# A change to a kernel

A Trainium2 kernel in raw Bass. Each change is traced through the code before it is run; then its result is given, and at the end why.

## The inputs

From the reference program:

~~~python
kernel_name = 'mk_metaformer_d1_conv_nchw256_r4_5e6be4'
~~~

The reference program's inputs, by name, type and shape:

~~~text
x: float32 [8, 64, 16, 16]
L0_conv_w_qkv: float32 [192, 64]
L0_conv_w_dw: float32 [192, 1, 5, 5]
L0_conv_w_pw: float32 [24, 8, 8]
L0_conv_w_proj: float32 [64, 128]
L0_conv_bn_gamma: float32 [64]
L0_conv_bn_beta: float32 [64]
L0_conv_bn_mean: float32 [64]
L0_conv_bn_var: float32 [64]
L0_ffn_Wg: float32 [64, 8]
L0_ffn_bg: float32 [8]
L0_ffn_W1: float32 [8, 64, 256]
L0_ffn_b1: float32 [8, 256]
L0_ffn_W2: float32 [8, 256, 64]
L0_ffn_b2: float32 [8, 64]
~~~

## The kernel

This version passes the check below. Parts that the changes do not touch are left out, as marked.

~~~python
from contextlib import ExitStack
import concourse.bass as bass
from concourse import mybir
import numpy as np
F32 = mybir.dt.float32
F32R = mybir.dt.float32r
ALU = mybir.AluOpType
ACT = mybir.ActivationFunctionType
AX = mybir.AxisListType
B, C, H, W = 8, 64, 16, 16
N = H * W
G, I = 24, 8
QKV = G * I
DY = DX = 5
PAD = DY // 2
HEADS = 16
HD = HEADS * I
HH = HD // 2
KW = HH + 1
NW = HD + HEADS
E, HID, KC = 8, 256, 2
PAIRS = B // 2
PARTS = 2
OF_PART = PAIRS // PARTS
TILES = 4
PT = TILES * 128
LN_C_EPS, LN_T_EPS, BN_EPS, ATT_EPS = 1e-6, 1e-5, 1e-5, 1e-15
C_HEAD = 0
# ... lines 29 to 49 stand in the diff
        def sb(name, shape, dt=F32):
            return ctx.enter_context(nc.sbuf_tensor(name, shape, dt))
        def sem(name):
            return ctx.enter_context(nc.semaphore(name))
        X = sb("X", [128, 4 * N])
# ... lines 55 to 62 stand in the diff
        WARM = sb("WARM", [128, 128])
        WP = sb("WP", [128, C])
        VEC = sb("VEC", [128, 4 * C + E])
# ... lines 66 to 70 left out
        INV = sb("INV", [128, 2, C])
        BIAS = sb("BIAS", [128, C])
        HALF = sb("HALF", [128, C])
        EULER = sb("EULER", [128, 16])
# ... lines 75 to 87 stand in the diff
        VAR1 = sb("VAR1", [128, 4, 16])
        DEV1 = sb("DEV1", [128, 16])
# ... lines 90 to 96 stand in the diff
        KR = sb("KR", [128, PAIRS, 4, HD])
        VM = sb("VM", [128, PAIRS, 2, 4, 2, KW])
        KV = sb("KV", [128, 2, 2, NW])
        DEN = sb("DEN", [128, 2, TILES, HEADS])
        SM = sb("SM", [128, PAIRS, 2, TILES])
        XS = sb("XS", [128, PAIRS, PT], F32R)
# ... lines 103 to 118 stand in the diff
        X2 = late(8, 2, C)
        XC2 = late(2, TILES, C)
        XHL = late(2, TILES, 2, C)
# ... lines 122 to 128 stand in the diff
                else hidden_more[:, slot - IN_MS, :]
        WH = W1[:, 0:2 * PT].rearrange("p (k t) -> p k t", k=2)
        outs = XP[:, :].rearrange("p (s n) -> p s n", s=PAIRS)
        PAR = CST[:, C_PAR:C_PAR + 2]
        PS = ctx.enter_context(nc.psum_tensor("PS", [128, 8, 512], F32))
# ... lines 134 to 146 stand in the diff
        TOKEN_BANK = 5
        GATE_BANKS = 1, 4
        QUAD = 4
        WEIGHTED, ADDED_BY_POOL = 6, 4
        x_in, dw_in = [sem("x_in_0"), sem("x_in_1")], sem("dw_in")
        cst_in, sel_in, pw_in, wq_in = sem("cst_in"), sem("sel_in"), sem("pw_in"), sem("wq_in")
        ones_made, ident_made, centre_made = sem("ones_made"), sem("ident_made"), sem("centre_made")
        vec_in, w1_in, w2_in = sem("vec_in"), sem("w1_in"), sem("w2_in")
# ... lines 155 to 174 stand in the diff
        a_filled, a_read = ([sem(f"a_{k}{s}") for s in range(PAIRS)] for k in ("filled", "read"))
        b_filled, b_read = ([sem(f"b_{k}{s}") for s in range(PAIRS)] for k in ("filled", "read"))
        A_KV, A_NUM, A_ATTT, A_XT = 1, 2, 3, 4
        B_QT, B_NUM, B_PROJ = 1, 2, 3
        gate_ready, gate_read = sem("gate_ready"), sem("gate_read")
        gap_ready, exp_ready, wdn_ready = sem("gap_ready"), sem("exp_ready"), sem("wdn_ready")
        turned, wt_read, tokens_read, wt_out = sem("turned"), sem("wt_read"), sem("tokens_read"), sem("wt_out")
        wb_in = [[sem(f"wb_in_{slot}{ep}") for ep in range(E // 2)] for slot in range(2)]
        h_ready, gelu_done, w2_done, y_read = sem("h_ready"), sem("gelu_done"), sem("w2_done"), sem("y_read")
        out_ready, stored, added = sem("out_ready"), sem("stored"), sem("added")
        wh_in, weighted, biased = sem("wh_in"), sem("weighted"), sem("biased")
        v_chain = sem("v_chain")
        def in_token_order(k, first, last):
            pixels = slice(first, last)
            return (XP[:, 512 * k:512 * k + 512].rearrange("p (r q t) -> p r q t", q=4, r=4)[:, pixels],
                    X[:, 512 * k:512 * k + 512].rearrange("p (t q r) -> p r q t", q=4, r=4)[:, pixels])
        def pixel(j, rows):
# ... lines 192 to 219 stand in the diff
        def _(sp):
            sp.dma_start(X[:, 0:2 * N], x[:, 0:2 * N]).then_inc(x_in[0], 16)
            sp.dma_start(X[:, 2 * N:4 * N], x[:, 2 * N:4 * N]).then_inc(x_in[1], 16)
            for h in range(2):
                sp.dma_start(WQ[C * h:C * h + C, :], w_qkv).then_inc(wq_in, 16)
            sp.dma_start(PW[:, :, :].rearrange("p g o -> p (g o)"),
                         w_pw.unsqueeze(0).broadcast_to([W, I, QKV])).then_inc(pw_in, 16)
            sp.dma_start(CST[:, :], consts).then_inc(cst_in, 16)
            sp.dma_start(VEC[:, :], vectors.unsqueeze(0).broadcast_to([128, 4 * C + E])).then_inc(vec_in, 16)
            sp.dma_start(WP[:, :], w_proj).then_inc(wp_in, 16)
# ... lines 230 to 242 left out
            def spread_weights(s):
# ... lines 244 to 246 left out
                for first, last in parts:
                    for b in range(2):
# ... lines 249 to 251 left out
                        i.then_inc(wb_in[s % 2][first], 16)
            def spread_over_hidden():
                sp.wait_ge(w_low, 3)
                for k in range(2):
                    sp.dma_start(WH[:, k, :].rearrange("p (b n) -> p b n", b=2),
                                 spread[PAIRS - 1].rearrange("(b e) n -> e b n", b=2)[WEIGHTED + k].unsqueeze(0)
                                 .broadcast_to([128, 2, N])).then_inc(wh_in, 16)
# ... lines 259 to 272 left out
            sp.wait_ge(stored, 16 * PAIRS)
        @block.gpsimd
        def _(pool):
            pool.memset(WARM[:, :], 0.0).then_inc(warm_set, 1)
            pool.memset(IDT[:, :], 1.0).then_inc(ones_made, 1)
# ... lines 278 to 287 left out
                               fill=1.0 - 1.0 / C, base=0, channel_multiplier=-1).then_inc(centre_made, 1)
            pool.memset(EPS1[:, :], LN_C_EPS).then_inc(pads_set, 1)
            pool.memset(HALF[:, :], -0.5).then_inc(pads_set, 1)
# ... lines 291 to 296 stand in the diff
                pool.tensor_copy(*in_token_order(k, 2 - k, 3 - k)).then_inc(xp_p, 1)
# ... lines 298 to 312 stand in the diff
            def exponential(part):
                tiles = SOFTMAX_PARTS[part]
# ... lines 315 to 324 left out
            for e in range(ADDED_BY_POOL):
                pool.wait_ge(y_read, E * s + e + 1)
                if e >= 1:
                    pool.wait_ge(added, e)
# ... lines 329 to 399 stand in the diff
                    act.wait_ge(b_filled[s - 2], B_NUM)
                for b in range(2):
                    i = act.activation(
                        QT[:, s % 2, b, :].rearrange("p (y q r) -> p r q y", q=4, r=4),
                        PS[:, CHAIN_BANK[s] + 1, :].rearrange("p (r q b y) -> p b r q y", r=4, q=4, b=2)[:, b],
                        ACT.Relu)
                i.then_inc(b_read[s], 1)
            def copy_attt(s):
# ... lines 408 to 410 left out
                act.activation(ATTT[:, s % 2, :], PS[:, CHAIN_BANK[s], :], ACT.Copy).then_inc(a_read[s], 1)
            def square_xc(s):
# ... lines 413 to 415 left out
                act.activation(SQ2[:, s % 2, :, 0:C], XC2[:, s % 2], ACT.Square, scale=C ** -0.5).then_inc(sq2_ready, 1)
            def copy_xs(s):
                act.wait_ge(a_filled[s], A_XT)
                act.activation(XS[:, s, :], PS[:, CHAIN_BANK[s], :], ACT.Copy).then_inc(a_read[s], 1)
            def read_tokens(s):
# ... lines 421 to 424 left out
                act.activation(outs[:, s, :], PS[:, TOKEN_BANK, 0:N], ACT.Copy).then_inc(tokens_read, 1)
            def gelu(s, e):
                for k in range(KC * e, KC * e + KC):
                    n = KC * E * s + k
                    act.wait_ge(h_ready, n + 1)
                    if n >= HRING:
# ... lines 431 to 448 stand in the diff
            square_xc(0)
            copy_attt(1)
# ... lines 451 to 478 left out
        def _(dve):
            chain = [0]
            def link(i):
# ... lines 482 to 489 stand in the diff
            def statistics(k):
                for jp in (2 * k, 2 * k + 1):
                    dve.wait_ge(tokens_up, jp + 1)
                    for n in range(4):
# ... lines 494 to 503 stand in the diff
            dve.wait_ge(stats_done, 2)
            dve.tensor_tensor(VAR1[:, 0, :], STATS[:, :, 1], STATS[:, :, 4], ALU.subtract)
            link(dve.tensor_tensor(VAR1[:, 1, :], STATS[:, :, 2], STATS[:, :, 5], ALU.add))
            link(dve.scalar_tensor_tensor(out=VAR1[:, 2, :], in0=VAR1[:, 0, :], scalar=0.25, in1=VAR1[:, 0, :],
                                          op0=ALU.mult, op1=ALU.mult))
            dve.scalar_tensor_tensor(out=VAR1[:, 3, :], in0=VAR1[:, 1, :], scalar=1.0 / C, in1=VAR1[:, 2, :],
                                     op0=ALU.mult, op1=ALU.add).then_inc(var_ready, 1)
# ... lines 511 to 515 left out
            link(dve.scalar_tensor_tensor(out=NWT[:, 2, :], in0=NWT[:, 1, :], scalar=-0.5, in1=NWT[:, 0, :],
                                          op0=ALU.mult, op1=ALU.mult))
            dve.scalar_tensor_tensor(out=R1[:, :, :].rearrange("p j h -> p (j h)"), in0=NWT[:, 2, :], scalar=1.5,
                                     in1=NWT[:, 0, :], op0=ALU.add, op1=ALU.mult).then_inc(r1_ready, 1)
            dve.wait_ge(r1_ready, 1)
            def scale_qkv(j):
# ... lines 522 to 583 stand in the diff
                    dve.wait_ge(b_filled[s - 2], B_NUM)
                kv = PS[:, CHAIN_BANK[s], 0:2 * KW].rearrange("p (b v) -> p b v", b=2)
                own = CST[:, C_HEAD:C_HEAD + HEADS].unsqueeze(1)
                for half in range(2):
                    rows, heads = slice(HH * half, HH * half + HH), slice(8 * half, 8 * half + 8)
# ... lines 589 to 591 left out
                dve.tensor_tensor(KV[:, s % 2, :, HD:NW], kv[:, :, HH:KW].broadcast_to([128, 2, HEADS]),
                                  own.broadcast_to([128, 2, HEADS]), ALU.mult).then_inc(a_read[s], 1)
# ... lines 594 to 617 left out
            def whole(s):
                dve.tensor_tensor(X2[:, 2 * s:2 * s + 2].rearrange("p h b c -> p b h c"),
                                  projected(s)[:, 0].rearrange("p (b h) c -> p b h c", b=2),
                                  XB[:, 0, TILES * s:TILES * s + TILES, :].rearrange("p (b h) c -> p b h c", b=2),
                                  ALU.add).then_inc(b_read[s], 1)
            def variance(s):
                dve.wait_ge(sq2_ready, s + 1)
                dve.tensor_reduce(SM[:, s, 0, :], SQ2[:, s % 2], AX.X, ALU.add).then_inc(v2_ready, 1)
            def scale(s):
# ... lines 627 to 630 left out
                dve.tensor_tensor(XHL[:, s % 2, :, 0, :].bitcast(F32R), XC2[:, s % 2],
                                  SM[:, s, 1, :].unsqueeze(2).broadcast_to([128, TILES, C]), ALU.mult).then_inc(hi_ready, 1)
# ... lines 633 to 639 left out
            def read_gates(part):
# ... lines 641 to 644 left out
                of = PS[:, GATE_BANKS[part], 0:2 * E * count].rearrange("p (t k e) -> p k t e", k=2, e=E)
                link(dve.tensor_tensor(logits, of[:, 0], VEC[:, 4 * C:4 * C + E].unsqueeze(1)
                                       .broadcast_to([128, count, E]), ALU.add))
                dve.tensor_tensor(logits, of[:, 1], logits, ALU.add).then_inc(gate_read, 1)
                dve.wait_ge(gate_read, part + 1)
            def gaps(part):
# ... lines 651 to 654 left out
                dve.tensor_tensor(GAP[:, 0, tiles], LARGEST[:, tiles, 1], LARGEST[:, tiles, 0],
                                  ALU.subtract).then_inc(gap_ready, 1)
# ... lines 657 to 666 left out
            def softmax(part):
                tiles, pairs = SOFTMAX_PARTS[part], slice(OF_PART * part, OF_PART * (part + 1))
# ... lines 669 to 682 left out
            def combine(s, ep):
# ... lines 684 to 692 left out
                def weigh(e):
                    bank, at, end = y_part(s, e)
# ... lines 695 to 716 left out
            def add_biases():
                s = PAIRS - 1
                dve.wait_ge(tokens_read, PAIRS)
                for first in (0, 2):
                    dve.wait_ge(wb_in[s % 2][first], 32 * (s // 2 + 1))
# ... lines 722 to 728 left out
            def weigh_last(e):
# ... lines 730 to 735 left out
                bank, at, end = y_part(s, e)
# ... lines 737 to 739 left out
            def finish():
                s = PAIRS - 1
                dve.wait_ge(added, ADDED_BY_POOL)
                for e in range(ADDED_BY_POOL, WEIGHTED):
                    dve.wait_ge(y_read, E * s + e + 1)
                    link(dve.tensor_tensor(outs[:, s, :], outs[:, s, :], WY[:, e % 4, :], ALU.add))
                dve.wait_ge(w2_done, E * PAIRS)
                bank, at, end = y_part(s, WEIGHTED)
                dve.tensor_tensor(outs[:, s, :], PS[:, bank, at:end], outs[:, s, :], ALU.add).then_inc(out_ready, 1)
# ... lines 749 to 761 stand in the diff
            attend(0)
            read_kv(2)
# ... lines 764 to 808 left out
        def _(pe):
            def mm(bank, cols, lhsT, rhs, start, stop, parts=128):
                return pe.matmul(PS[0:parts, bank, cols[0]:cols[1]], lhsT, rhs, start=start, stop=stop)
# ... lines 812 to 825 left out
            def turn_tokens(k):
                pe.wait_ge(xp_v, k + 1)
                for j in range(4 * k, 4 * k + 4):
# ... lines 829 to 832 left out
                    i = pe.transpose(PS[:, STATS_BANKS[j // 2], 128 * (j % 2):128 * (j % 2) + 128],
                                     pixel(j, slice(0, 128)), IDT[:, :])
                    if j % 2 == 1:
                        i.then_inc(tokens_up, 1)
            def centre_weights():
# ... lines 838 to 850 stand in the diff
                    for h in (0, 1) if j % 2 == 0 else (1, 0):
                        rows = slice(C * h, C * h + C)
                        i = mm(QKV_BANKS[jp][h], (QKV * (j % 2), QKV * (j % 2) + QKV),
                               pixel(j, rows), WQC[rows, :], True, True)
                i.then_inc(qkv_ready, 1)
            pe.wait_ge(ident_made, 1)
            turn_tokens(0)
# ... lines 858 to 912 stand in the diff
                        i = pe.matmul(PS[rows, CHAIN_BANK[s], 0:2 * KW], KR[:, s, r, rows],
# ... lines 914 to 919 stand in the diff
            def num(s):
                pe.wait_ge(a_read[s], A_KV)
                pe.wait_ge(b_read[s], B_QT)
                for t in range(TILES):
                    i = mm(CHAIN_BANK[s] + t // 2, (NW * (t % 2), NW * (t % 2) + NW),
# ... lines 925 to 934 left out
            def proj(s):
                pe.wait_ge(a_read[s], A_ATTT)
                pe.wait_ge(wps_ready, 1)
# ... lines 938 to 947 left out
            def gate(part):
                pairs = range(OF_PART * part, OF_PART * (part + 1))
# ... lines 950 to 954 left out
                for s in pairs:
                    for t in range(TILES):
                        at = 2 * E * (TILES * (s - pairs[0]) + t)
# ... lines 958 to 960 left out
            def tokens(s):
                if s == 0:
                    pe.wait_ge(b_read[PAIRS - 1], B_PROJ)
# ... lines 964 to 990 left out
            def second_layer(s, e):
                pe.wait_ge(gelu_done, KC * (E * s + e) + KC)
                bank, at, end = y_part(s, e)
                if s == PAIRS - 1:
                    if bank in Y_BANKS:
                        pe.wait_ge(y_read, E * s - 4 + 2 * Y_BANKS.index(bank))
                    elif bank == TOKEN_BANK:
                        pe.wait_ge(tokens_read, PAIRS)
                    else:
                        pe.wait_ge(gelu_done, KC * E * PAIRS - 4 + LAST_Y_BANKS.index(bank) - 4 + 1)
# ... lines 1001 to 1013 left out
                for k, b in ((0, 0), (0, 1), (1, 1), (1, 0)):
                    i = pe.matmul(PS[C * b:C * b + C, bank, at:end],
# ... lines 1016 to 1028 stand in the diff
            attt(0)
            qt(2)
            qt(3)
# ... lines 1032 to 1081 left out
def kernel(x, L0_conv_w_qkv, L0_conv_w_dw, L0_conv_w_pw, L0_conv_w_proj, L0_conv_bn_gamma, L0_conv_bn_beta,
# ... lines 1083 to 1087 left out
    consts, select = constants()
    w_dw = a(L0_conv_w_dw).reshape(G, I, DY, DX).transpose(3, 1, 0, 2).reshape(DX * I, G * DY)
# ... lines 1090 to 1112 left out
~~~

## The check

Each version is built for the chip and then run in the instruction-level simulator with its race detector on. The run must end, and the outputs must be finite and agree with the reference within bounds. A version can fail by a data race, a semaphore race, a deadlock, NaN or inf, wrong values, a read of memory that it has not written, or a refusal by the build. The simulator fills memory that was never written with NaN and refuses most reads of bytes that still belong to an earlier tile. The race detector takes semaphore waits and drains, with what follows from them, as order. Queue order serves between TensorE's matmuls and transposes, except in the row-tile case below; on another engine it does not order a compute instruction's write after an earlier compute instruction's read, whatever the distance. It also counts as data races, when nothing orders them, two engines on one PSUM bank and 32-partition quadrant, reads included; two matmuls from different row tiles of one tiling mode into one bank and quadrant; and two Pool instructions in which different Q7 cores both read or both write the same 16 partitions, the cores being counted from each operand's start partition. A wait on an engine's compute instruction covers its earlier compute instructions. Most reads of SBUF or PSUM bytes last written under another tensor's name are refused, padding included.

## Change 1, to the kernel above

~~~diff
--- before.py
+++ after.py
@@ -29,21 +29,22 @@
 C_PAR = C_HEAD + HEADS
 C_IOTA = C_PAR + 2
 C_END = C_IOTA + E
-SELW = (2 * W - 1) * I
 LOW = 64
+SPAN = 11
+BLOCK = 4
+SHIFTS, FIRST_SHIFT, PADDED = 8, -2, 12
+LATE_SIZE = 6400
 def constants():
     c = np.zeros((128, C_END), np.float32)
     p = np.arange(128)
     c[:, C_HEAD:C_HEAD + HEADS] = (p // I)[:, None] == np.arange(HEADS)
     c[:, C_PAR:C_PAR + 2] = ((p // H) % 2)[:, None] == np.arange(2)
     c[:, C_IOTA:C_IOTA + E] = np.arange(E)
-    s = np.zeros((DX, I, 2 * W - 1, I), np.float32)
+    s = np.zeros((DX, I, SPAN, I), np.float32)
     for dx in range(DX):
         for i in range(I):
-            s[dx, i, dx - PAD + W - 1, i] = 1
-    both = np.zeros((LOW + DX * I, SELW), np.float32)
-    both[0:DX * I] = both[LOW:] = s.reshape(DX * I, SELW)
-    return c, both
+            s[dx, i, dx + 3, i] = 1
+    return c, s.reshape(DX * I, SPAN * I)
 def build(nc, x, w_qkv, w_dw, w_pw, w_proj, vectors, wg, w1, b1, w2, b2, consts, select, out):
     ctx = ExitStack()
     with ctx:
@@ -55,8 +56,8 @@
         CEN = sb("CEN", [128, 128])
         IDT = sb("IDT", [128, 128])
         CST = sb("CST", [128, C_END])
-        SELF = sb("SELF", [LOW + DX * I, SELW])
-        WDF = sb("WDF", [LOW + DX * I, G * DY])
+        SEL = sb("SEL", [DX * I, SPAN * I])
+        WD = sb("WD", [DX * I, G * DY])
         PW = sb("PW", [128, G, I])
         WQ = sb("WQ", [128, QKV])
         WQC = sb("WQC", [128, QKV])
@@ -75,13 +76,13 @@
         EPS1 = sb("EPS1", [128, 1])
         WPS = sb("WPS", [128, 2, C])
         WPM = sb("WPM", [128, 1])
-        SEL = sb("SEL", [LOW + DX * I, SELW], F32R)
-        WD = sb("WD", [LOW + DX * I, G * DY], F32R)
         WGS = sb("WGS", [128, 2, E], F32R)
         WT = sb("WT", [2 * OF_PART * E, PARTS, N])
         W1H, W1L = sb("W1H", [128, E * HID], F32R), sb("W1L", [128, E * HID], F32R)
-        RS = sb("RS", [128, G, DY, W])
-        BAND = sb("BAND", [128, G * DY * 128])
+        PWQ = sb("PWQ", [128, 3, 2, I])
+        RS = sb("RS", [128, SHIFTS, 2 * 3 * DY])
+        BANDS = sb("BANDS", [128, 3 * 2 * DY, PADDED * I])
+        LATE = sb("LATE", [128, LATE_SIZE])
         XP = sb("XP", [128, 4 * N])
         WY = sb("WY", [128, 4, N])
         STATS = sb("STATS", [128, 16, 6])
@@ -90,7 +91,10 @@
         NWT = sb("NWT", [128, 3, 16])
         R1 = sb("R1", [128, 8, 2])
         MS = sb("MS", [128, 16, 3 * HD])
-        QP = sb("QP", [128, G, H * B])
+        MSQ = sb("MSQ", [128, PAIRS, 3, 8, BLOCK, I])
+        HEADWISE = sb("HEADWISE", [128, 2, 3 * 8 * 128])
+        QP = HEADWISE[:, 0, :].rearrange("p (q g t) -> p q g t", q=3, g=2)
+        CV = HEADWISE[:, 1, :].rearrange("p (n r t) -> p n r t", n=3, r=4)
         XB = sb("XB", [128, 2, 16, C])
         XBM = sb("XBM", [128, 16])
         SQ2 = sb("SQ2", [128, 2, TILES, C + 1])
@@ -103,16 +107,17 @@
         PLACE = sb("PLACE", [128, 16, E], mybir.dt.uint32)
         GAP = sb("GAP", [128, 5, 16])
         WDN = sb("WDN", [128, 2, PAIRS, 2, E])
-        band = BAND[:, :].rearrange("p (g d m) -> p g d m", g=G, d=DY)
         taken = [0]
         def late(*dims):
             first = taken[0]
             taken[0] += int(np.prod(dims))
-            assert taken[0] <= G * DY * 128
+            assert taken[0] <= LATE_SIZE
             names = " ".join("abcde"[:len(dims)])
-            return BAND[:, first:taken[0]].rearrange(f"p ({names}) -> p {names}", **dict(zip("abcde", dims)))
+            return LATE[:, first:taken[0]].rearrange(f"p ({names}) -> p {names}", **dict(zip("abcde", dims)))
         HRING, IN_MS = 16, 12
-        hidden_more = late(HRING - IN_MS, PT)
+        over = HEADWISE[:, :, :].rearrange("p k t -> p (k t)")
+        hidden_more = over[:, 0:(HRING - IN_MS) * PT].rearrange("p (a b) -> p a b", b=PT)
+        WB = over[:, (HRING - IN_MS) * PT:(HRING - IN_MS) * PT + 2 * E * N].rearrange("p (a b c) -> p a b c", a=2, b=E)
         QT = late(2, 2, N)
         ATT = late(2, TILES, HD)
         ATTT = late(2, PT)
@@ -122,7 +127,6 @@
         LOGITS = late(16, E)
         LARGEST = late(16, E)
         ONEHOT = late(2, 16, E)
-        WB = late(2, E, N)
         def hidden(n):
             slot = n % HRING
             return MS[:, :, :].rearrange("p j c -> p (j c)")[:, PT * slot:PT * slot + PT] if slot < IN_MS \
@@ -134,13 +138,12 @@
         SOFTMAX_PARTS = slice(0, OF_PART * TILES), slice(OF_PART * TILES, PAIRS * TILES)
         STATS_BANKS, WQC_BANK, WARM_BANK = (0, 1, 6, 2), 7, 7
         WARM_UPS, TILE_BANKS = 3, (7, 5)
-        RS_BANKS = (3, 4, 5, 7)
+        RS_BANK = 3
         XT_BANKS = (3, 4)
         QKV_BANKS = (0, 1), (2, 6), (3, 4), (5, 7)
-        SCALED_V, SCALED_S = 8, 8
-        ON_POOL = 2
-        CONV_RING = (5, 6, 7, 0)
-        LAST_BANKS = (1, 0, 2)
+        TURNED_BANKS = (0, 1), (2, 6), (3, 4)
+        CONV_BANKS = (5, 7, 0, 1), (2, 6, 3, 4), (5, 7, 0, 1)
+        BACK_BANKS = (5, 7), (2, 6), (3, 4)
         CHAIN_BANK = (6, 0, 2, 4)
         H_FEW, H_MANY, FEW = (6, 7), (0, 1, 6, 7), 6
         Y_BANKS, LAST_Y_BANKS = (2, 3, 4), (2, 3, 4, 5, 6, 7, 0, 1)
@@ -155,20 +158,20 @@
         b1_in, b2_in, wp_in = sem("b1_in"), sem("b2_in"), sem("wp_in")
         warm_set = sem("warm_set")
         pads_set = sem("pads_set")
-        sel_high, wd_split = sem("sel_high"), sem("wd_split")
+        pwq_made, zeros_set = sem("pwq_made"), sem("zeros_set")
         rs_ready, rs_copied = sem("rs_ready"), sem("rs_copied")
         tokens_up, stats_done = sem("tokens_up"), sem("stats_done")
         wqc_ready, wqc_copied = sem("wqc_ready"), sem("wqc_copied")
         xp_v, xp_s, xp_p = sem("xp_v"), sem("xp_s"), sem("xp_p")
         var_ready, dev1_ready, r1_ready = sem("var_ready"), sem("dev1_ready"), sem("r1_ready")
         qkv_ready, scaled_v, scaled_s = sem("qkv_ready"), sem("scaled_v"), sem("scaled_s")
-        qp_first, qp_ready = sem("qp_first"), sem("qp_ready")
-        band_v, band_s, band_p = sem("band_v"), sem("band_s"), sem("band_p")
-        conv_ready, conv_moved = sem("conv_ready"), sem("conv_moved")
+        heads_turned, qp_v, qp_s = sem("heads_turned"), sem("qp_v"), sem("qp_s")
+        band_p, conv_ready, cv_v, cv_s = sem("band_p"), sem("conv_ready"), sem("cv_v"), sem("cv_s")
+        back_turned, q_first, q_moved = sem("back_turned"), sem("q_first"), sem("q_moved")
         xt_ready, xb_ready = sem("xt_ready"), sem("xb_ready")
         bn_guarded, inv_ready, wps_ready = sem("bn_guarded"), sem("inv_ready"), sem("wps_ready")
         w_high, w_low = sem("w_high"), sem("w_low")
-        ones_set, k_ready, v_ready, v_more = sem("ones_set"), sem("k_ready"), sem("v_ready"), sem("v_more")
+        ones_set, k_ready, v_more = sem("ones_set"), sem("k_ready"), sem("v_more")
         sq2_wanted, sq2_ready = sem("sq2_wanted"), sem("sq2_ready")
         v2_ready, r2_ready = sem("v2_ready"), sem("r2_ready")
         xh_ready, hi_ready = sem("xh_ready"), sem("hi_ready")
@@ -192,28 +195,31 @@
             return XP[rows, 128 * j:128 * j + 128]
         def qkv_heads(j, h):
             pair, xr = divmod(j, 4)
-            return (MS[:, 4 * (2 * h + pair) + xr, 0:3 * HD].rearrange("p (q h i) -> p h q i", q=3, i=I)[:, 0:8],
+            return (MSQ[:, 2 * h + pair, :, :, xr, :].rearrange("p q h i -> p h q i"),
                     PS[:, QKV_BANKS[j // 2][h], QKV * (j % 2):QKV * (j % 2) + QKV]
                     .rearrange("p (h q i) -> p h q i", q=3, i=I))
-        def head(h):
-            return MS[:, :, :].rearrange("p j (q h i) -> p h q j i", q=3, i=I)[:, h]
+        def first_half(s, q):
+            return MSQ[:, s, q].rearrange("p h x i -> p x h i")
+        def second_half(n, s):
+            half, k = divmod(s, 2)
+            return PS[:, BACK_BANKS[n][k], :].rearrange("p (f x c) -> p f x c", f=2, x=4)[:, half]
         def h_bank(n):
             return H_FEW[n % 2] if n < FEW else H_MANY[(n - FEW) % 4]
         def h_before(n):
             return max((m for m in range(n) if h_bank(m) == h_bank(n)), default=None)
-        def quarter_rs(k):
-            return (RS[:, :, :, 4 * k:4 * k + 4].rearrange("p g d x -> p (g d) x"),
-                    PS[:, RS_BANKS[k], 0:480].rearrange("p (x m) -> p m x", x=4))
         def masked_v(s, half, b):
-            return (VM[:, s, half, :, b, 0:HH], MS[:, 4 * s:4 * s + 4, 2 * HD + HH * half:2 * HD + HH * half + HH],
-                    PAR[:, b:b + 1])
+            of = first_half(s, 2) if half == 0 else second_half(0, s)
+            to = VM[:, s, half, :, b, 0:HH]
+            return (to.rearrange("p x (h i) -> p x h i", h=8) if half == 0 else to, of, PAR[:, b:b + 1])
         def y_part(s, e):
             bank, at = (LAST_Y_BANKS[min(e, WEIGHTED)], 0) if s == PAIRS - 1 else (Y_BANKS[(E * s + e) // 2 % 3], N * (e % 2))
             return bank, at, at + N
-        def band_factors(g):
-            return (band[:, g].rearrange("p d (x o) -> p (d x) o", o=I),
-                    RS[:, g].rearrange("p d x -> p (d x)").unsqueeze(2).broadcast_to([128, DY * W, I]),
-                    PW[:, g, :].unsqueeze(1).broadcast_to([128, DY * W, I]))
+        def band_factors(q, g):
+            return (BANDS[:, DY * (2 * q + g):DY * (2 * q + g) + DY, 2 * I:2 * I + SHIFTS * I]
+                    .rearrange("p d (x o) -> p d x o", o=I),
+                    RS[:, :, 3 * DY * g + DY * q:3 * DY * g + DY * q + DY].rearrange("p x d -> p d x").unsqueeze(3)
+                    .broadcast_to([128, DY, SHIFTS, I]),
+                    PWQ[:, q, g, :].unsqueeze(1).unsqueeze(1).broadcast_to([128, DY, SHIFTS, I]))
         spread = nc.dram_tensor("spread_dram", (PAIRS, 2 * E, N), F32, kind="Internal").ap()
         block = ctx.enter_context(nc.Block())
         @block.sync
@@ -291,6 +297,8 @@
             pool.memset(EULER[:, :], float(np.e)).then_inc(pads_set, 1)
             pool.memset(SQ2[:, :, :, C:C + 1], LN_T_EPS).then_inc(pads_set, 1)
             pool.memset(KV[:, :, :, :], 0.0).then_inc(pads_set, 1)
+            pool.memset(BANDS[:, :, 0:2 * I], 0.0).then_inc(zeros_set, 1)
+            pool.memset(BANDS[:, :, (PADDED - 2) * I:PADDED * I], 0.0).then_inc(zeros_set, 1)
             pool.wait_ge(pads_set, 5)
             for k in range(2):
                 pool.wait_ge(x_in[k], 16)
@@ -298,15 +306,27 @@
             pool.wait_ge(cst_in, 16)
             pool.tensor_copy(VM[:, :, :, :, :, HH].rearrange("p s h r b -> p (s h r) b"),
                              PAR.unsqueeze(1).broadcast_to([128, 8 * PAIRS, 2])).then_inc(ones_set, 1)
-            pool.wait_ge(rs_copied, 4)
             pool.wait_ge(pw_in, 16)
-            for g in range(ON_POOL):
-                pool.tensor_tensor(*band_factors(g), ALU.mult).then_inc(band_p, 1)
+            pool.wait_ge(ones_set, 1)
+            for r in range(4):
+                rows = slice(32 * r, 32 * r + 32)
+                pool.tensor_copy(PWQ[rows, :, :, :], PW[rows].rearrange("p (g r q) o -> p r q g o", g=2, r=4)[:, r])\
+                    .then_inc(pwq_made, 1)
+            pool.wait_ge(pwq_made, 4)
+            pool.wait_ge(rs_copied, 1)
+            for n in range(3):
+                for g in range(2):
+                    pool.tensor_tensor(*band_factors(2 - n, g), ALU.mult).then_inc(band_p, 1)
             pool.wait_ge(vec_in, 16)
             pool.tensor_scalar(INV[:, 0, :], VEC[:, 3 * C:4 * C], BN_EPS, None, ALU.add).then_inc(bn_guarded, 1)
             pool.wait_ge(bn_guarded, 1)
             pool.tensor_tensor(INV[:, 1, 0:C // 2], INV[:, 0, 0:C // 2], HALF[:, 0:C // 2], ALU.pow).then_inc(inv_ready, 1)
             pool.tensor_tensor(INV[:, 1, C // 2:C], INV[:, 0, C // 2:C], HALF[:, C // 2:C], ALU.pow).then_inc(inv_ready, 1)
+            pool.wait_ge(scaled_v, 8)
+            pool.wait_ge(scaled_s, 8)
+            for s in range(PAIRS):
+                pool.tensor_copy(MS[:, 4 * s:4 * s + 4, 0:HH].rearrange("p x (h i) -> p x h i", h=8), first_half(s, 0))\
+                    .then_inc(q_first, 1)
             def deviation(s):
                 pool.wait_ge(v2_ready, s + 1)
                 pool.tensor_tensor(SM[:, s, 1, :], SM[:, s, 0, :], HALF[:, 0:TILES], ALU.pow).then_inc(r2_ready, 1)
@@ -329,71 +349,66 @@
                 pool.tensor_tensor(outs[:, s, :], outs[:, s, :], WY[:, e % 4, :], ALU.add).then_inc(added, 1)
         @block.scalar
         def _(act):
-            act.dma_start(WDF[:, :], w_dw).then_inc(dw_in, 16)
-            act.dma_start(SELF[:, :], select).then_inc(sel_in, 16)
+            act.dma_start(WD[:, :], w_dw[0:DX * I, :]).then_inc(dw_in, 16)
+            act.dma_start(SEL[:, :], select).then_inc(sel_in, 16)
             act.preload_act_table(ACT.Sqrt)
             act.wait_ge(x_in[0], 16)
             act.activation(*in_token_order(0, 3, 4), ACT.Copy).then_inc(xp_s, 1)
             act.wait_ge(x_in[1], 16)
             act.activation(*in_token_order(1, 2, 4), ACT.Copy).then_inc(xp_s, 1)
-            act.wait_ge(sel_in, 16)
-            act.activation(SEL[:, :], SELF[:, :], ACT.Copy).then_inc(sel_high, 1)
             def scale_qkv(j, h):
                 act.wait_ge(qkv_ready, j // 2 + 1)
                 to, of = qkv_heads(j, h)
                 act.activation(to, of, ACT.Copy, scale=R1[:, j, h:h + 1]).then_inc(scaled_s, 1)
-            def copy_rs(k):
-                act.wait_ge(rs_ready, k + 1)
-                act.activation(*quarter_rs(k), ACT.Copy).then_inc(rs_copied, 1)
+            def copy_rs():
+                act.wait_ge(rs_ready, 1)
+                act.activation(RS[:, :, :].rearrange("p x d -> p (x d)"), PS[:, RS_BANK, 0:SHIFTS * 2 * 3 * DY], ACT.Copy)\
+                    .then_inc(rs_copied, 1)
             act.wait_ge(wqc_ready, 1)
             act.activation(WQC[:, :], PS[:, WQC_BANK, 0:QKV], ACT.Copy).then_inc(wqc_copied, 1)
-            copy_rs(0)
-            copy_rs(1)
+            copy_rs()
             act.wait_ge(var_ready, 1)
             act.wait_ge(pads_set, 5)
             act.activation(DEV1[:, :], VAR1[:, 3, :], ACT.Sqrt, bias=EPS1[:, :]).then_inc(dev1_ready, 1)
-            copy_rs(2)
-            copy_rs(3)
             act.wait_ge(r1_ready, 1)
-            for j in range(SCALED_S):
+            for j in range(8):
                 scale_qkv(j, 1)
-            def bands(g):
-                for o in range(I):
-                    i = act.activation(band[:, g].rearrange("p d (x o) -> p o (d x)", o=I)[:, o],
-                                       RS[:, g].rearrange("p d x -> p (d x)"), ACT.Copy, scale=PW[:, g, o:o + 1])
-                i.then_inc(band_s, 1)
+            def fill_qp(n):
+                act.wait_ge(heads_turned, 2 * n + 2)
+                act.activation(QP[:, 2 - n, 1, :], PS[:, TURNED_BANKS[n][1], :], ACT.Copy).then_inc(qp_s, 1)
+            def take_conv(n):
+                for r in (2, 3):
+                    act.wait_ge(conv_ready, 4 * n + r + 1)
+                    act.activation(CV[:, n, r, :], PS[:, CONV_BANKS[n][r], 0:256], ACT.Copy).then_inc(cv_s, 1)
             def split_high():
                 act.preload_act_table(ACT.Gelu)
                 act.wait_ge(w1_in, 64)
                 act.activation(W1H[:, :], W1[:, :], ACT.Copy).then_inc(w_high, 1)
                 act.activation(WGS[:, 0, :], WG[:, :], ACT.Copy).then_inc(w_high, 1)
-            def relu_k(s, half):
-                act.activation(KR[:, s, :, HH * half:HH * half + HH],
-                               MS[:, 4 * s:4 * s + 4, HD + HH * half:HD + HH * half + HH], ACT.Relu).then_inc(k_ready, 1)
             def first_heads(s):
-                relu_k(s, 0)
+                act.activation(KR[:, s, :, 0:HH].rearrange("p x (h i) -> p x h i", h=8), first_half(s, 1), ACT.Relu)\
+                    .then_inc(k_ready, 1)
                 for b in range(2):
                     to, of, one = masked_v(s, 0, b)
                     act.activation(to, of, ACT.Copy, scale=one)
-            act.wait_ge(rs_copied, 4)
-            act.wait_ge(pw_in, 16)
-            bands(2)
-            bands(5)
-            bands(8)
-            act.wait_ge(scaled_v, SCALED_V)
-            act.wait_ge(scaled_s, SCALED_S)
+            def second_k(s):
+                act.wait_ge(back_turned, 2 + s % 2 + 1)
+                act.activation(KR[:, s, :, HH:HD], second_half(1, s), ACT.Relu).then_inc(k_ready, 1)
+            fill_qp(0)
+            fill_qp(1)
+            fill_qp(2)
+            act.wait_ge(scaled_v, 8)
+            act.wait_ge(scaled_s, 8)
             act.wait_ge(cst_in, 16)
-            first_heads(0)
-            bands(11)
+            for s in range(3):
+                first_heads(s)
+            take_conv(0)
+            first_heads(3)
             split_high()
-            bands(14)
-            first_heads(1)
-            bands(17)
-            first_heads(2)
-            bands(20)
-            first_heads(3)
-            bands(23)
-            act.wait_ge(conv_moved, 9)
+            take_conv(1)
+            for s in (0, 2, 1, 3):
+                second_k(s)
+            take_conv(2)
             def relu_qt(s):
                 act.wait_ge(b_filled[s], B_QT)
                 if s >= 2:
@@ -431,18 +446,13 @@
                         act.wait_ge(w2_done, (n - HRING) // KC + 1)
                     act.activation(hidden(n), PS[:, h_bank(n), :], ACT.Gelu, bias=B1[:, k:k + 1]).then_inc(gelu_done, 1)
             act.wait_ge(b1_in, 16)
-            def second_heads(s):
-                relu_k(s, 1)
-                if s >= 1:
-                    for b in range(2):
-                        to, of, one = masked_v(s, 1, b)
-                        act.activation(to, of, ACT.Copy, scale=one).then_inc(v_more, 1)
-            second_heads(0)
-            second_heads(1)
-            second_heads(2)
+            def second_q(s):
+                act.wait_ge(back_turned, 4 + s % 2 + 1)
+                act.activation(MS[:, 4 * s:4 * s + 4, HH:HD], second_half(2, s), ACT.Copy).then_inc(q_moved, 1)
+            second_q(0)
+            second_q(1)
             relu_qt(0)
             relu_qt(1)
-            second_heads(3)
             copy_attt(0)
             relu_qt(2)
             relu_qt(3)
@@ -482,8 +492,6 @@
                 chain[0] += 1
                 i.then_inc(v_chain, 1)
                 dve.wait_ge(v_chain, chain[0])
-            def bands(g):
-                dve.tensor_tensor(*band_factors(g), ALU.mult).then_inc(band_v, 1)
             def order_tokens(k):
                 dve.wait_ge(x_in[k], 16)
                 dve.tensor_copy(*in_token_order(k, 0, 2 - k)).then_inc(xp_v, 1)
@@ -494,10 +502,6 @@
                         i = dve.bn_stats(STATS[:, 4 * jp + n, :], PS[:, STATS_BANKS[jp], C * n:C * n + C])
                 i.then_inc(stats_done, 1)
             order_tokens(0)
-            dve.wait_ge(dw_in, 16)
-            link(dve.tensor_copy(WD[:, :], WDF[:, :]))
-            dve.tensor_tensor(WD[LOW:LOW + DX * I, :], WDF[LOW:LOW + DX * I, :], WD[LOW:LOW + DX * I, :].bitcast(F32),
-                              ALU.subtract).then_inc(wd_split, 1)
             order_tokens(1)
             statistics(0)
             statistics(1)
@@ -522,62 +526,57 @@
                 dve.wait_ge(qkv_ready, j // 2 + 1)
                 to, of = qkv_heads(j, 0)
                 dve.tensor_scalar(to, of, R1[:, j, 0:1], None, ALU.mult).then_inc(scaled_v, 1)
-            for j in range(SCALED_V):
+            for j in range(8):
                 scale_qkv(j)
-            dve.wait_ge(scaled_v, SCALED_V)
-            dve.wait_ge(scaled_s, SCALED_S)
-            dve.wait_ge(pads_set, 5)
-            qp = QP[:, :, :].rearrange("p g (y b) -> p g b y", b=B)
-            def move_head(h):
-                dve.wait_ge(conv_ready, h + 1)
-                of = PS[:, CONV_RING[h % 4], 0:3 * 128].rearrange("p (q y b) -> p q b y", q=3, b=B)
-                dve.transpose(head(8 + h), of).then_inc(conv_moved, 1)
-            def move_last(q):
-                dve.wait_ge(conv_ready, 10 - q)
-                dve.transpose(head(15)[:, q], PS[:, LAST_BANKS[q], 0:128].rearrange("p (y b) -> p b y", b=B))\
-                    .then_inc(conv_moved, 1)
-            for h in range(8):
-                if h == 0:
-                    dve.transpose(qp[:, 0], head(0)[:, 0]).then_inc(qp_first, 1)
-                    dve.transpose(qp[:, 1:3], head(0)[:, 1:3]).then_inc(qp_ready, 1)
-                else:
-                    dve.transpose(qp[:, 3 * h:3 * h + 3], head(h)).then_inc(qp_ready, 1)
-                if h == 1:
-                    dve.wait_ge(rs_copied, 4)
-                    dve.wait_ge(pw_in, 16)
-                if h > 0:
-                    bands(3 * h)
-                    bands(3 * h + 1)
-                if h >= 3:
-                    move_head(h - 3)
-                if h == 5:
-                    dve.wait_ge(inv_ready, 2)
-                    dve.wait_ge(vec_in, 16)
-                    dve.wait_ge(wp_in, 16)
-                    link(dve.tensor_tensor(INV[:, 0, :], INV[:, 1, :], VEC[:, 0:C], ALU.mult))
-                    link(dve.tensor_tensor(BIAS[:, :], VEC[:, 2 * C:3 * C], INV[:, 0, :], ALU.mult))
-                    link(dve.tensor_tensor(BIAS[:, :], VEC[:, C:2 * C], BIAS[:, :], ALU.subtract))
-                    link(dve.tensor_tensor(WPS[:, 0, :], WP[:, :], INV[:, 0, :], ALU.mult))
-                    link(dve.tensor_reduce(WPM[:, :], WPS[:, 0, :], AX.X, ALU.add))
-                    dve.scalar_tensor_tensor(out=WPS[:, 1, :], in0=WPM[:, :].broadcast_to([128, C]), scalar=-1.0 / C,
-                                             in1=WPS[:, 0, :], op0=ALU.mult, op1=ALU.add).then_inc(wps_ready, 1)
-                if h == 6:
-                    for k in range(2):
-                        dve.wait_ge(xt_ready, k + 1)
-                        i = dve.tensor_tensor(
-                            XB[:, 0, :, :].rearrange("p (h t) c -> p t h c", h=2)[:, 4 * k:4 * k + 4],
-                            PS[:, XT_BANKS[k], :].rearrange("p (t h c) -> p t h c", t=4, h=2),
-                            BIAS[:, :].unsqueeze(1).unsqueeze(1).broadcast_to([128, 4, 2, C]), ALU.add)
-                        i.then_inc(xb_ready, 1)
-                if h == 7:
-                    dve.wait_ge(xb_ready, 2)
-                    link(dve.tensor_reduce(XBM[:, :], XB[:, 0, :, :], AX.X, ALU.add))
-                    link(dve.scalar_tensor_tensor(out=XB[:, 1, :, :], in0=XBM[:, :].unsqueeze(2).broadcast_to([128, 16, C]),
-                                                  scalar=-1.0 / C, in1=XB[:, 0, :, :], op0=ALU.mult, op1=ALU.add))
-            move_head(5)
-            move_head(6)
-            move_last(2)
-            dve.wait_ge(conv_moved, 8)
+            def fill_qp(n):
+                dve.wait_ge(heads_turned, 2 * n + 1)
+                dve.tensor_copy(QP[:, 2 - n, 0, :], PS[:, TURNED_BANKS[n][0], :]).then_inc(qp_v, 1)
+            def take_conv(n):
+                for r in (0, 1):
+                    dve.wait_ge(conv_ready, 4 * n + r + 1)
+                    dve.tensor_copy(CV[:, n, r, :], PS[:, CONV_BANKS[n][r], 0:256]).then_inc(cv_v, 1)
+            def second_v(s):
+                dve.wait_ge(back_turned, s % 2 + 1)
+                for b in range(2):
+                    dve.tensor_scalar(*masked_v(s, 1, b), None, ALU.mult).then_inc(v_more, 1)
+            def second_q(s):
+                dve.wait_ge(back_turned, 4 + s % 2 + 1)
+                dve.tensor_copy(MS[:, 4 * s:4 * s + 4, HH:HD], second_half(2, s)).then_inc(q_moved, 1)
+            def normalisation():
+                dve.wait_ge(inv_ready, 2)
+                dve.wait_ge(vec_in, 16)
+                dve.wait_ge(wp_in, 16)
+                link(dve.tensor_tensor(INV[:, 0, :], INV[:, 1, :], VEC[:, 0:C], ALU.mult))
+                link(dve.tensor_tensor(BIAS[:, :], VEC[:, 2 * C:3 * C], INV[:, 0, :], ALU.mult))
+                link(dve.tensor_tensor(BIAS[:, :], VEC[:, C:2 * C], BIAS[:, :], ALU.subtract))
+                link(dve.tensor_tensor(WPS[:, 0, :], WP[:, :], INV[:, 0, :], ALU.mult))
+                link(dve.tensor_reduce(WPM[:, :], WPS[:, 0, :], AX.X, ALU.add))
+                dve.scalar_tensor_tensor(out=WPS[:, 1, :], in0=WPM[:, :].broadcast_to([128, C]), scalar=-1.0 / C,
+                                         in1=WPS[:, 0, :], op0=ALU.mult, op1=ALU.add).then_inc(wps_ready, 1)
+            def residual():
+                for k in range(2):
+                    dve.wait_ge(xt_ready, k + 1)
+                    i = dve.tensor_tensor(
+                        XB[:, 0, :, :].rearrange("p (h t) c -> p t h c", h=2)[:, 4 * k:4 * k + 4],
+                        PS[:, XT_BANKS[k], :].rearrange("p (t h c) -> p t h c", t=4, h=2),
+                        BIAS[:, :].unsqueeze(1).unsqueeze(1).broadcast_to([128, 4, 2, C]), ALU.add)
+                    i.then_inc(xb_ready, 1)
+            def centred_residual():
+                dve.wait_ge(xb_ready, 2)
+                link(dve.tensor_reduce(XBM[:, :], XB[:, 0, :, :], AX.X, ALU.add))
+                link(dve.scalar_tensor_tensor(out=XB[:, 1, :, :], in0=XBM[:, :].unsqueeze(2).broadcast_to([128, 16, C]),
+                                              scalar=-1.0 / C, in1=XB[:, 0, :, :], op0=ALU.mult, op1=ALU.add))
+            fill_qp(0)
+            fill_qp(1)
+            fill_qp(2)
+            dve.wait_ge(cst_in, 16)
+            take_conv(0)
+            for s in (0, 2, 1, 3):
+                second_v(s)
+            normalisation()
+            take_conv(1)
+            residual()
+            take_conv(2)
             def read_kv(s):
                 dve.wait_ge(a_filled[s], A_KV)
                 if s >= 2:
@@ -749,13 +748,12 @@
             def split_low(part):
                 cols = slice(E * HID // 2 * part, E * HID // 2 * (part + 1))
                 dve.tensor_tensor(W1L[:, cols], W1[:, cols], W1H[:, cols].bitcast(F32), ALU.subtract).then_inc(w_low, 1)
-            for b in range(2):
-                dve.tensor_scalar(*masked_v(0, 1, b), None, ALU.mult).then_inc(v_ready, 1)
-            move_last(1)
+            second_q(2)
+            second_q(3)
             dve.wait_ge(w_high, 2)
             split_low(0)
-            move_last(0)
             read_kv(0)
+            centred_residual()
             split_low(1)
             dve.tensor_tensor(WGS[:, 1, :], WG[:, :], WGS[:, 0, :].bitcast(F32), ALU.subtract).then_inc(w_low, 1)
             read_kv(1)
@@ -838,13 +836,15 @@
                 pe.wait_ge(centre_made, 1)
                 pe.wait_ge(wq_in, 32)
                 mm(WQC_BANK, (0, QKV), CEN[:, :], WQ[:, :], True, True).then_inc(wqc_ready, 1)
-            def rs(k):
-                pe.wait_ge(sel_high, 1)
-                pe.wait_ge(wd_split, 1)
-                for j in range(4):
-                    xo = 4 * k + j
-                    i = mm(RS_BANKS[k], (120 * j, 120 * j + 120), SEL[:, (W - 1 - xo) * I:(W - 1 - xo) * I + 128],
-                           WD[:, :], True, True)
+            def rs():
+                pe.wait_ge(sel_in, 16)
+                pe.wait_ge(dw_in, 16)
+                for n in range(SHIFTS):
+                    for r in range(4):
+                        at = 2 * 3 * DY * n
+                        i = pe.matmul(PS[32 * r:32 * r + 32, RS_BANK, at:at + 2 * 3 * DY].rearrange("p (g d) -> p g d", g=2),
+                                      SEL[:, I * (SHIFTS - 1 - n):I * (SHIFTS - 1 - n) + BLOCK * I],
+                                      WD[:, :].rearrange("k (g r d) -> k r g d", g=2, r=4)[:, r], start=True, stop=True)
                 i.then_inc(rs_ready, 1)
             def qkv(jp):
                 for j in (2 * jp, 2 * jp + 1):
@@ -858,55 +858,84 @@
             warm_up(1)
             turn_tokens(1)
             centre_weights()
-            rs(0)
-            rs(1)
-            rs(2)
+            rs()
             pe.wait_ge(wqc_copied, 1)
-            rs(3)
             pe.wait_ge(stats_done, 2)
             qkv(0)
             qkv(1)
-            pe.wait_ge(rs_copied, 3)
+            pe.wait_ge(rs_copied, 1)
             qkv(2)
-            pe.wait_ge(rs_copied, 4)
             qkv(3)
-            pe.wait_ge(scaled_v, 6)
-            pe.wait_ge(scaled_s, 6)
-            for t in range(8):
-                i = pe.transpose(PS[:, XT_BANKS[t // 4], 128 * (t % 4):128 * (t % 4) + 128],
-                                 X[:, 128 * t:128 * t + 128], IDT[:, :])
-                if t % 4 == 3:
-                    i.then_inc(xt_ready, 1)
-            pe.wait_ge(scaled_v, SCALED_V)
-            pe.wait_ge(scaled_s, SCALED_S)
-            for h in range(8):
-                if h >= 4:
-                    pe.wait_ge(conv_moved, h - 3)
-                for q in (2, 1, 0) if h == 7 else (0, 1, 2):
-                    bank, at = (LAST_BANKS[q], 0) if h == 7 else (CONV_RING[h % 4], 128 * q)
-                    if h == q == 0:
-                        pe.wait_ge(qp_first, 1)
-                    else:
-                        pe.wait_ge(qp_ready, h + 1)
-                    if 3 * h + q < ON_POOL:
-                        pe.wait_ge(band_p, 3 * h + q + 1)
-                    elif q < 2:
-                        pe.wait_ge(band_v, 2 * h + q + 1 - ON_POOL)
-                    else:
-                        pe.wait_ge(band_s, h + 1)
-                    for dy in (PAD, 0, 1, 3, 4):
-                        first, last = max(0, PAD - dy), min(H, H + PAD - dy)
-                        i = mm(bank, (at + B * first, at + B * last), band[:, 3 * h + q, dy, :],
-                               QP[:, 3 * h + q, B * (first + dy - PAD):B * (last + dy - PAD)], dy == PAD, dy == DY - 1)
-                    if q == 2 or h == 7:
-                        i.then_inc(conv_ready, 1)
+            def turn_heads(n, pairs, last):
+                for g in range(2):
+                    for s in pairs:
+                        i = pe.transpose(PS[:, TURNED_BANKS[n][g], 128 * s:128 * s + 128],
+                                         MSQ[:, s, 2 - n, 4 * g:4 * g + 4].rearrange("p h x i -> p (h x i)"), IDT[:, :])
+                    if last:
+                        i.then_inc(heads_turned, 1)
+            def turn_back(n):
+                pe.wait_ge(cv_v, 2 * n + 2)
+                pe.wait_ge(cv_s, 2 * n + 2)
+                for k in range(2):
+                    for r in range(4):
+                        i = pe.transpose(PS[:, BACK_BANKS[n][k], :]
+                                         .rearrange("p (x g r o) -> p r g x o", x=8, g=2, r=4)[:, r],
+                                         CV[:, n, r, 128 * k:128 * k + 128], IDT[:, :])
+                    i.then_inc(back_turned, 1)
+            def turn_input():
+                for t in range(8):
+                    i = pe.transpose(PS[:, XT_BANKS[t // 4], 128 * (t % 4):128 * (t % 4) + 128],
+                                     X[:, 128 * t:128 * t + 128], IDT[:, :])
+                    if t % 4 == 3:
+                        i.then_inc(xt_ready, 1)
+            TAPS = [(off, dy) for dy in (PAD, 0, 1, 3, 4) for off in (0, 1, -1)]
+            def conv(n, between):
+                q = 2 - n
+                pe.wait_ge(band_p, 2 * n + 2)
+                pe.wait_ge(zeros_set, 2)
+                for m, (off, dy) in enumerate(TAPS):
+                    if m in between:
+                        between[m]()
+                    y0, y1 = max(0, PAD - dy), min(H, H + PAD - dy)
+                    t0, t1 = max(0, -off), min(BLOCK, BLOCK - off)
+                    for r in range(4):
+                        rows = slice(32 * r, 32 * r + 32)
+                        for c in range(4):
+                            g, half = divmod(c, 2)
+                            at = BLOCK * I * (1 - off)
+                            i = pe.matmul(
+                                PS[32 * c:32 * c + 32, CONV_BANKS[n][r], 0:256]
+                                .rearrange("p (s t y) -> p s t y", s=2, t=8)[:, :, 2 * t0:2 * t1, y0:y1],
+                                BANDS[rows, DY * (2 * q + g) + dy, at:at + BLOCK * I],
+                                QP[rows, q, g, :].rearrange("p (s t y) -> p s t y", s=4, t=8)
+                                [:, 2 * half:2 * half + 2, 2 * (t0 + off):2 * (t1 + off), y0 + dy - PAD:y1 + dy - PAD],
+                                start=m == 0, stop=m == len(TAPS) - 1)
+                        if m == len(TAPS) - 1:
+                            i.then_inc(conv_ready, 1)
+            pe.wait_ge(scaled_v, 4)
+            pe.wait_ge(scaled_s, 4)
+            turn_heads(0, (0, 2), False)
+            turn_heads(1, (0, 2), False)
+            pe.wait_ge(scaled_v, 8)
+            pe.wait_ge(scaled_s, 8)
+            turn_heads(0, (1, 3), True)
+            turn_heads(1, (1, 3), True)
+            turn_heads(2, range(PAIRS), True)
+            pe.wait_ge(qp_v, 1)
+            pe.wait_ge(qp_s, 1)
+            conv(0, {})
+            pe.wait_ge(qp_v, 3)
+            pe.wait_ge(qp_s, 3)
+            conv(1, {6: lambda: turn_back(0)})
+            def turn_k_and_input():
+                turn_back(1)
+                turn_input()
+            pe.wait_ge(v_more, 2 * PAIRS)
+            conv(2, {6: turn_k_and_input})
             def kv(s):
-                pe.wait_ge(k_ready, PAIRS + s + 1)
-                if s == 0:
-                    pe.wait_ge(v_ready, 2)
-                    pe.wait_ge(ones_set, 1)
-                else:
-                    pe.wait_ge(v_more, 2 * s)
+                pe.wait_ge(k_ready, 2 * PAIRS)
+                pe.wait_ge(v_more, 2 * PAIRS)
+                pe.wait_ge(ones_set, 1)
                 for r in range(4):
                     for half in (0, 1) if r % 2 == 0 else (1, 0):
                         rows = slice(HH * half, HH * half + HH)
@@ -914,6 +943,8 @@
                                       VM[:, s, half, r].rearrange("p b v -> p (b v)"), start=r == 0, stop=r == 3)
                 i.then_inc(a_filled[s], 1)
             def qt(s):
+                pe.wait_ge(q_first, PAIRS)
+                pe.wait_ge(q_moved, PAIRS)
                 for r in range(4):
                     i = pe.transpose(PS[:, CHAIN_BANK[s] + 1, 128 * r:128 * r + 128], MS[:, 4 * s + r, 0:HD], IDT[:, :])
                 i.then_inc(b_filled[s], 1)
@@ -1016,13 +1047,14 @@
                                   W2[:, KC * e + k, :], hidden(KC * (E * s + e) + k)[:, N * b:N * b + N],
                                   start=begins and k == 0, stop=ends and k == KC - 1)
                 i.then_inc(w2_done, 1)
-            pe.wait_ge(conv_moved, 9)
+            kv(0)
             pe.wait_ge(xb_ready, 2)
-            kv(0)
-            pe.wait_ge(conv_moved, 10)
+            turn_back(2)
+            pe.wait_ge(cv_v, 6)
+            pe.wait_ge(cv_s, 6)
+            kv(1)
             qt(0)
             qt(1)
-            kv(1)
             num(0)
             kv(2)
             num(1)
~~~

### Trace

1. The diff in order.
 - Constants: SEL becomes [40, 88]. The LOW duplication goes.
 - Buffers: SELF, WDF, BAND and the old QP go. PWQ, RS [128,8,30], BANDS [128,30,96], LATE, MSQ and HEADWISE (QP, CV) arrive. WB and hidden_more move onto HEADWISE.
 - Banks: RS_BANK 3; TURNED_BANKS (0,1),(2,6),(3,4); CONV_BANKS (5,7,0,1),(2,6,3,4),(5,7,0,1); BACK_BANKS (5,7),(2,6),(3,4).
 - Semaphores: pwq_made, zeros_set, heads_turned, qp_v, qp_s, cv_v, cv_s, back_turned, q_first, q_moved.
 - Helpers: qkv_heads, first_half, second_half, masked_v, band_factors.
 - Pool: zero edges, PWQ, six bands, the q_first copies.
 - ACT: copy_rs, fill_qp, take_conv, second_k, second_q(0..1).
 - DVE: fill_qp, take_conv, second_v, residual, second_q(2..3).
 - PE: rs, turn_heads, conv, turn_back, kv and qt waits.

2. Sizes. `late` takes QT 1024, ATT 1024, ATTT 1024, X2 1024, XC2 512, XHL 1024, LOGITS 128, LARGEST 128, ONEHOT 256: 6144, under 6400. HEADWISE holds 2×3072 = 6144; hidden_more takes 2048 and WB 2·8·256 = 4096, which ends at 6144 exactly. BAND alone gave up 15360 floats, more than LATE, MSQ, HEADWISE and BANDS add beyond the old QP and RS, so space shrinks or stays close to it.

3. Is the convolution indexing right? In `rs`, n=0 reads SEL columns 56:88 and n=7 reads 0:32, both inside 88. A nonzero needs 7-n+xi = dx+3, so n = xi+4-dx, which is output offset xi+2-dx plus 2, as FIRST_SHIFT=-2 says. BANDS holds offsets -4..7: two zero groups, eight filled, two zero groups. off=1 reads columns 0:32 (offsets -4..-1), off=0 reads 32:64, off=-1 reads 64:96. These match input block t+off. PWQ takes head 4g+r on rows 32r, the same split as the WD view. The values agree.

4. Row tiles. conv's r selects the bank and c the quadrant: r=0 writes bank 5, r=3 writes bank 1. No two row tiles share a bank and quadrant. The Trainium skill's PSUM page warns that `first_mm` clears a whole bank × quadrant; each such region here has one group, begun by the full-coverage tap off=0, dy=PAD, so nothing is lost.

5. PE reuse of banks. turn_heads(0) and (1), pairs (0,2), follow scaled_v and scaled_s at 4, so QKV banks 0,1,2,6 are read; the rest follow 8, which frees 3,4,5,7. conv(0) takes banks 0,1 after qp_v 1 and qp_s 1. conv(1) takes 2,6,3,4 after 3 and 3. turn_back(0) takes 5,7 after cv_v 2 and cv_s 2. turn_back(1) and turn_input take 2,6 and 3,4 after 4 and 4. conv(2) takes 5,7 after `v_more, 2 * PAIRS` = 8, and 0,1 were already covered by cv_s 2. turn_back(2) takes 3,4 after xb_ready 2. Each reuse closes on a wait.

6. The turned layout. CV partition is (g, half, x, o). The output view `p (x g r o) -> p r g x o` at r writes g, then x8 = 4·half+x, then o. So a bank is (half, x, 64 head columns), and `second_half` reads half,k = divmod(s,2). For s=2: half 1, k 0. Data is correct.

7. Could the queues deadlock? second_v needs back_turned 2, issued inside conv(1), which needs only bands and QP. conv(2) needs v_more 8, then inside it cv_v 4 and cv_s 4, which DVE and ACT give before needing back_turned 3. second_k's four increments come after turn_back(1); kv(0) needs k_ready 8 (four from first_heads, four from second_k). turn_back(2) needs cv_v 6 and cv_s 6 from take_conv(2), placed before both second_q groups. qt needs q_first 4 and q_moved 4. No cycle shows.

8. Semaphore counts. q_moved is raised by ACT twice and DVE twice, and qt waits for all 4, so no partial value can satisfy it. heads_turned 1..6 and back_turned 1..6 have PE as the only setter. The first-half V writes carry no increment, but second_k's later k_ready covers earlier ACT instructions.

9. Pool. PWQ copies r=0..3 follow ones_set and are waited at pwq_made 4 before the bands read them. zeros_set 2 is waited by conv. pads_set still reaches 5. This closes.

10. Which engine pairs read PSUM at once? fill_qp: DVE reads TURNED_BANKS[n][0], ACT [n][1]: distinct. take_conv: DVE r=0,1, ACT r=2,3: distinct banks. second_v is DVE only on 5,7; second_k is ACT only on 2,6; residual is DVE only on 3,4. second_q is split by s between the two engines: do these land on one bank?

11. ACT runs `second_q(0)` and `second_q(1)`; DVE runs `second_q(2)` and `second_q(3)`. With n=2 and BACK_BANKS[2] = (3,4):
 - s=0 (ACT): half 0, k 0, bank 3, columns 0:256.
 - s=1 (ACT): half 0, k 1, bank 4, columns 0:256.
 - s=2 (DVE): half 1, k 0, bank 3, columns 256:512.
 - s=3 (DVE): half 1, k 1, bank 4, columns 256:512.
 All span 128 partitions, so every quadrant is shared.

12. Is anything between them? ACT: `act.wait_ge(back_turned, 4 + s % 2 + 1)` gives 5 for s=0, 6 for s=1. DVE has the same text: 5 for s=2, 6 for s=3. Both are released by the same PE transpose. Before it ACT has take_conv(2) and a wait on b1_in; DVE has take_conv(2). Their increments, q_moved, are waited only by PE. Neither engine waits for the other, so the bank-3 reads are unordered, and likewise bank 4. Disjoint columns do not help: the Trainium skill's PSUM page says any two engines on one bank × quadrant collide, ScalarE read against VectorE read included, at disjoint columns too.

13. Weighing. Layout, space, accumulation, bank reuse and progress hold in the printed lines. The unordered ACT and DVE reads of banks 3 and 4 exist on every schedule, since no semaphore path joins them, and the detector counts reads. They should be met when turn_back(2) releases both engines, before any output. The forecast is a PSUM bank conflict reported as a data race.

Verdict before the run: it fails with a data race (chance of passing: 4 in 100).

### Result

The version failed with a data race.

~~~text
PsumBankConflict: PSUM bank conflict (core 0): Activation READ(PS) and the earlier DVE READ(PS) both use PSUM bank 3, partitions 0-31, and nothing orders them: the earlier instruction is DVE instruction #60 and engine Activation is only synchronized with DVE instructions through #59.
Prior Instruction I-603 : DVE TensorCopy wait:S[back_turned]>=5 out=[dt.float32@MS_set+3136:[[6144, 128], [384, 4], [1, 64]]] in=[dt.float32@PS_set+1792:[[4096, 128], [1, 256]]]  update:S[q_moved]++1
Current Instruction I-263 : ACT Activation wait:S[back_turned]>=5 out=[dt.float32@MS_set+64:[[6144, 128], [384, 4], [1, 64]]] in=[dt.float32@PS_set+1536:[[4096, 128], [1, 256]], 0, 1, 0] func=ActivationFunctionType.Copy  update:S[q_moved]++1
~~~

## Trying a fix

Steps 10 to 12 of the trace found this fault. The Activation read at PS offset 1536 is `second_q(0)`, and the DVE read at 1792 is `second_q(2)`: bank 3, both released by `back_turned` 5. A repair must give each bank one reader, in bank 4 too.

~~~diff
--- before.py
+++ after.py
@@ -451,5 +451,5 @@
                 act.activation(MS[:, 4 * s:4 * s + 4, HH:HD], second_half(2, s), ACT.Copy).then_inc(q_moved, 1)
             second_q(0)
-            second_q(1)
+            second_q(2)
             relu_qt(0)
             relu_qt(1)
@@ -749,5 +749,5 @@
                 cols = slice(E * HID // 2 * part, E * HID // 2 * (part + 1))
                 dve.tensor_tensor(W1L[:, cols], W1[:, cols], W1H[:, cols].bitcast(F32), ALU.subtract).then_inc(w_low, 1)
-            second_q(2)
+            second_q(1)
             second_q(3)
             dve.wait_ge(w_high, 2)
~~~

ACT now reads only bank 3 and DVE only bank 4. The wait `4 + s % 2 + 1` gives ACT 5 and DVE 6, matching the bank each reads. `q_moved` still reaches 4, and `qt(0)` waits for it before the chain reuses either bank. No count or space changes. The remaining risk is a later fault that this one hid, perhaps in the reuse of HEADWISE by `WB` and `hidden_more`, whose ordering rests partly on left-out lines. Chance of passing: 85 in 100.

The patched version passed the check.

The pass confirms that, in the simulator, giving ACT bank 3 and DVE bank 4 cures the fault; the patched version was not run on a chip. No wait is added and the shared copying stays, though DVE's first copy now waits for `back_turned` 6 instead of 5. "a repair must give each bank one reader" is too strong: a semaphore wait between the two readers of each bank would also do.

## Why change 1 failed

The deciding rule is that two engines on one PSUM bank and 32-partition quadrant need an order between them even when both only read. It is in the check and in the Trainium skill's PSUM page. Before the change DVE alone moved the convolution's results out of PSUM, in `move_head` and `move_last`, and ACT's `second_heads` read them from MS in SBUF.

A chip can be harmed: that page measures overlapping ScalarE and VectorE reads, disjoint columns included, as raising `PSUM_COLLISION` and mostly returning wrong data. This kernel on a chip: not run.

The trace in hindsight. Steps 11 and 12 decided it: the bank and columns of each `second_q`, then the search for a wait between ACT and DVE.

Step 7 is false in one clause: conv(1) "needs only bands and QP". It is called with `{6: lambda: turn_back(0)}`, and `turn_back(0)` waits for `cv_v` 2 and `cv_s` 2. Both come from `take_conv(0)`, which precedes `second_v` on DVE and `second_k` on ACT, so progress still holds.

The pass of the patched version, which leaves the convolution, the bands and the semaphore counts unchanged, supports the closings of steps 3 to 9 in the simulator.

To carry over. When the evacuation of PSUM banks is divided between ScalarE and VectorE, work out the bank of every piece from the index arithmetic. Two column halves of one bank given to two engines need an order between them wherever they share a 32-partition quadrant, even if both engines only read.
